# A change to a kernel

A Trainium2 kernel in raw Bass. Each change is traced through the code before it is run; then its result is given, and at the end why.

## The inputs

From the reference program:

~~~python
kernel_name = 'mk_xattn_ffn_d2_seqx_r4_3a98b7'
~~~

The reference program's inputs, by name, type and shape:

~~~text
x: float32 [4, 512, 512]
ctx_2048: float32 [4, 512, 512]
mask_BxS2_bk0: bool [4, 512]
L0_ffn_gate_w: float32 [1408, 512]
L0_ffn_up_w: float32 [1408, 512]
L0_ffn_down_w: float32 [512, 1408]
L0_ffn_gate_s: float32 [1408]
L0_ffn_up_s: float32 [1408]
L0_ffn_down_s: float32 [512]
L1_ffn_w_gate: float32 [2048, 512]
L1_ffn_w_up: float32 [2048, 512]
L1_ffn_w_down: float32 [512, 2048]
~~~

## The kernel

This version passes the check below. Parts that the changes do not touch are left out, as marked.

~~~python
import concourse.bass as bass
from concourse import mybir
from contextlib import ExitStack
T, D, B, S2 = 2048, 512, 4, 512
I0, I1 = 1408, 2048
P = 128
NT = T // P
TPB = NT // B
KD = D // P
C0, C1 = I0 // P, I1 // P
PAIRS = NT // 2
FP8_MAX, ACT_FLOOR, W_FLOOR = 448.0, 1e-4, 1e-6
Q_EPS, LN_EPS = 1e-5, 1e-5
HALF_OFFSET = 1536.0
ROUND_HALF = 2.0 ** 23 + 0x6600
ROUND_E4M3 = 1.5 * 2.0 ** 20
E4M3_LEAST = 2.0 ** -6
EXPONENT = 0x7F800000
MASKED = -1e30
ISQ_D, ISQ_I1 = float(D) ** -0.5, float(I1) ** -0.5
SM_SCALE = float(D) ** -0.5
def fused_blocks(nc, x, ctx_t, ctx_n, mask, gate_t, up_t, down_t, gate_s, up_s, down_s,
                 wg_t, wu_t, wd_t, had512, had128, eye, half, out):
    fp32, bf16, fp16 = mybir.dt.float32, mybir.dt.bfloat16, mybir.dt.float16
    i32, u8 = mybir.dt.int32, mybir.dt.uint8
    ALU = mybir.AluOpType
    ACT = mybir.ActivationFunctionType
    AX = mybir.AxisListType
    RMAX, RADD = bass.bass_isa.ReduceOp.max, bass.bass_isa.ReduceOp.add
    with ExitStack() as ctx:
        def sb(name, shape, dt=fp32):
            return ctx.enter_context(nc.sbuf_tensor(name, shape, dt))
        def sem(name):
            return ctx.enter_context(nc.semaphore(name))
        X = sb("X", [P, NT, D])
        H512 = sb("H512", [P, KD, D], fp16)
        H128 = sb("H128", [P, P])
        I32 = sb("I32", [P, P])
        I16 = sb("I16", [P, P], fp16)
        mhalf = sb("mhalf", [P, 1])
        bn, mv, carrier, ve, rstd = {}, {}, {}, {}, {}
        for r in ("a", "b"):
            bn[r], mv[r], carrier[r] = sb("bn_" + r, [P, 2, 6]), sb("mv_" + r, [P, 2, 2]), sb("carrier_" + r, [P, 2])
# ... lines 44 to 65 left out
        KB = 256
        arena = sb("arena", [P, 161 * KB])
        def cut(kb, words, dt=fp32):
            a = arena[:, int(kb * KB):int(kb * KB) + words]
            return a if dt == fp32 else a.bitcast(dt)
# ... lines 71 to 102 left out
        c_xT = [cut(4 + 2 * u, 512).rearrange("p (k m) -> p k m", k=KD) for u in range(2)]
        c_p = [cut(8 + 2 * u, 512) for u in range(2)]
        c_pT = [cut(12 + 2 * u, 512).rearrange("p (k m) -> p k m", k=KD) for u in range(2)]
        HA = [cut(82 + 8 * u, 2048) for u in range(2)]
        HB = cut(98, 2048)
        HC = [cut(106 + 8 * u, 2048) for u in range(2)]
        hT = cut(122, 2048).rearrange("p (c m) -> p c m", c=C1)
        Y = cut(130, 2048)
        yr = cut(138, 2048)
        yrh = yr.bitcast(fp16).rearrange("p (c m t) -> p c m t", m=P, t=2)
        HD = cut(0, 2048)
        HL = [cut(34 + 8 * u, 2048) for u in range(2)]
        yqT = cut(150, 1024, bf16).rearrange("p (c m) -> p c m", c=C1)
# ... lines 116 to 126 left out
        ps = ctx.enter_context(nc.psum_tensor("ps", [P, 8, 512], fp32))
        def bank(i):
            return ps[:, i, :]
        def bank4(i):
            return ps[:, i, :].rearrange("p (k m) -> p k m", k=4)
        x_in = [sem(f"x_in{e}") for e in range(B)]
        x0_in = [sem("x_in_tile0"), sem("x_in_tile1")]
        cT0_in = [sem(f"cT_in0_{b}") for b in range(KD)]
        cT_in, const_in, row_in, had_in = [sem(f"cT_in{e}") for e in range(B)], sem("const_in"), sem("row_in"), sem("had_in")
# ... lines 136 to 153 left out
        ctx2_in = sem("ctx2_in")
        c_xn_r, c_tp, c_xT_r, c_sc, c_neg, c_p_r, c_ptp, c_pT_r, c_ro, c_norm, c_add = (
            sem("c_" + n) for n in ("xn_ready", "transposed", "xT_ready", "scores", "neg_max", "probs", "probs_transposed", "pT_ready", "readout", "norm", "added"))
        d_xn_r, d_tp, d_xh_r, d_xl_r, d_f, d_fsm, d_fr, d_qtp, d_qT_r, d_gu, d_sil_r, d_h_r = (
            sem("d_" + n) for n in ("xn_ready", "transposed", "xh_ready", "xl_ready", "fwht", "front_smalls", "front_rounded", "q_transposed", "qT_ready", "gate_up", "silu", "hidden"))
        d_bf0, d_bfp, d_bfl = sem("d_butterfly_first"), sem("d_butterfly_pool"), sem("d_butterfly_last_tile")
        d_htp, d_hT_r, d_y, d_Y_r, d_ysm, d_yr, d_yqtp, d_yqT_r, d_dn, d_add = (
            sem("d_" + n) for n in ("h_transposed", "hT_ready", "y_product", "Y_ready", "y_smalls", "y_rounded", "yq_transposed", "yqT_ready", "down", "added"))
        out_done = sem("out_done")
        x_v = x.rearrange("(t p) d -> p t d", p=P)
        out_v = out.rearrange("(t p) d -> p t d", p=P)
        def tile_of(t, j):
            return t[:, bass.ds(j, 1), :].rearrange("p a d -> p (a d)")
        def wait(eng, s, v):
            if not isinstance(v, int) or v > 0:
                eng.wait_ge(s, v)
        def tiles(eng, body, lead, lag, start=None, stop=None):
            first = lag + 2 + lag % 2
            end = NT - lead - (NT - lead) % 2
            for k in range(-lead if start is None else start, first):
                body(k, k % 2)
            with eng.Fori(first // 2, end // 2) as pair:
                for u in range(2):
                    body(2 * pair + u, u)
            for k in range(end, NT + lag if stop is None else stop):
                body(k, k % 2)
        def blocks(t, e):
            return t[:, e, :, :].rearrange("p k (n m) -> p (k n) m", m=P)
        def spread(t, e):
            return t[:, e, :].unsqueeze(2).to_broadcast([P, 16, P])
        def at(k, n):
            return isinstance(k, int) and k == n
        def turn_bank(j, n):
            return n % 2 + (0 if at(j, NT - 2) or at(j, NT - 1) else 6)
        def yq_bank(j, n):
            return n + (2 if at(j, NT - 3) or at(j, NT - 2) or at(j, NT - 1) else 6)
        def y_bank(j, n):
            return n - 2 if at(j, NT - 1) and n >= 2 else 6 + n % 2
        def down_bank(j):
            return 4 if at(j, NT - 3) or at(j, NT - 1) else 5
        def front_bank(j, i):
            return i if at(j, 0) else 4 + i
        def on(j):
            return not isinstance(j, int) or 0 <= j < NT
        block = ctx.enter_context(nc.Block())
        w1_src = [w.rearrange("(k p) i -> p k i", p=P) for w in (wg_t, wu_t)] + [wd_t.rearrange("(c p) n -> p c n", p=P)]
        def w1_chunk(n):
            if n < 8:
                return w1_src[n // 4][:, n % 4, :]
            return w1_src[2][:, 4 * (n - 8):4 * (n - 8) + 4, :]
        @block.sync
        def _(sp):
            def ctx_load(e):
                if e >= 2:
                    sp.wait_ge(wdq_r, KD * (e - 1))
                sp.dma_start(ctxT[:, e % 2, :, :], ctx_t[e].rearrange("(k p) m -> p k m", p=P)).then_inc(cT_in[e], 16)
            def x_load(e):
                sp.dma_start(X[:, TPB * e:TPB * e + TPB, :], x_v[:, TPB * e:TPB * e + TPB, :]).then_inc(x_in[e], 16)
            sp.dma_start(X[:, 0, :], x_v[:, 0, :]).then_inc(x0_in[0], 16)
            for dst, src in ((mhalf[:, :], half), (I32[:, :], eye)):
                sp.dma_start(dst, src).then_inc(const_in, 16)
            sp.dma_start(X[:, 1, :], x_v[:, 1, :]).then_inc(x0_in[1], 16)
            sp.dma_start(ctxT[:, 0, 3, :], ctx_t[0][3 * P:4 * P, :]).then_inc(cT0_in[3], 16)
            sp.dma_start(X[:, 2:4, :], x_v[:, 2:4, :]).then_inc(x_in[0], 16)
            for dst, src in ((gs[:, :], gate_s), (us[:, :], up_s), (ds_row[:, :], down_s), (cut(156, 512).bitcast(i32)[0:1, :], mask)):
                sp.dma_start(dst, src).then_inc(row_in, 16)
            sp.wait_ge(gu_in, 32)
            ctx_load(1)
            x_load(1)
            for dst, src in ((H128[:, :], had128), (H512[:, :, :], had512.rearrange("(k p) m -> p k m", p=P))):
                sp.dma_start(dst, src).then_inc(had_in, 16)
            x_load(2)
            x_load(3)
            def w1a_load(k):
                if k >= 2:
                    sp.wait_ge(w1a_done, 3 * (k - 1))
                for i in range(2):
                    sp.dma_start(w1a[k % 2][:, i, :], w1_src[i][:, k // 4, D * (k % 4):D * (k % 4) + D]).then_inc(w1a_in[k % 2], 16)
                sp.dma_start(w1a[k % 2][:, 2, :], w1_src[2][:, k, :]).then_inc(w1a_in[k % 2], 16)
            for k in range(NT):
                if k == 2:
# ... lines 235 to 237 left out
                w1a_load(k)
            sp.wait_ge(mask_r, 2)
            sp.wait_ge(ds_ps, 1)
            sp.wait_ge(a_add, NT)
            for e in range(B):
                if e:
                    sp.wait_ge(ctx2_in, 32 * e)
                for t, src in enumerate((ctx_t, ctx_n)):
                    sp.dma_start(ctxs[:, B - 1 - e, t, :, :], src[e].rearrange("(k p) m -> p k m", p=P)).then_inc(ctx2_in, 16)
            sp.wait_ge(w1a_done, 3 * NT)
            sp.wait_ge(b_add, NT)
            for n in range(12):
                if n >= 2:
                    sp.wait_ge(w1_done, n - 1)
                sp.dma_start(w1raw[n % 2], w1_chunk(n)).then_inc(w1_in[n % 2], 16)
            for j in range(NT):
                sp.wait_ge(d_add, j + 1)
                sp.dma_start(out_v[:, j, :], X[:, j, :]).then_inc(out_done, 16)
            sp.wait_ge(out_done, 16 * NT)
        @block.gpsimd
        def _(pool):
            def root(g, j, u):
                r = room[g]
                pool.wait_ge(st_step[g], 4 * j + 4)
                nc.gpsimd.tensor_tensor(rstd[r][:, u, :], ve[r][:, u, :], mhalf[:, :], ALU.pow).then_inc(st_rstd[g], 1)
            def context_add(e, b):
                pool.wait_ge(c_grid, 8 * e + (8 if e else 2 * b + 2))
                nc.gpsimd.tensor_tensor(wdq[:, e % 2, b, :], wdq[:, e % 2, b, :], ctxT[:, e % 2, b, :], ALU.add).then_inc(c_pround, 1)
            def context_subtract(e, b, n):
                pool.wait_ge(c_pround, n)
                nc.gpsimd.tensor_tensor(wdq[:, e % 2, b, :], wdq[:, e % 2, b, :], ctxT[:, e % 2, b, :], ALU.subtract).then_inc(c_pround, 1)
# ... lines 269 to 305 left out
            tiles(pool, lambda k, u: on(k) and root("c", k, u), 0, 0)
            def first_tile_subtract(s):
                if s == 0:
                    pool.wait_ge(d_bf0, 2)
                else:
                    pool.wait_ge(d_bfp, 2 * s)
                src, dst = ((HB, HA[0]), (HA[0], HD), (HD, HC[0]))[s]
                a, b = (t.rearrange("p (a t w) -> p a t w", t=2, w=2 * P << s) for t in (src, dst))
                nc.gpsimd.tensor_tensor(b[:, :, 1, :], a[:, :, 0, :], a[:, :, 1, :], ALU.subtract).then_inc(d_bfp, 1)
            def pool_stages(j, u):
                pool.wait_ge(d_bf0, 2 * j + 2)
                for s, (src, dst) in enumerate(((HB, HA[u]), (HA[u], HD), (HD, HC[u]))):
                    if s:
                        pool.wait_ge(d_bfp, 6 * j + 2 * s)
                    else:
                        wait(pool, d_bfp, 6 * j)
                    if s == 2:
                        wait(pool, d_htp, 4 * j - 4)
                    a, b = (t.rearrange("p (a t w) -> p a t w", t=2, w=2 * P << s) for t in (src, dst))
                    nc.gpsimd.tensor_tensor(b[:, :, 0, :], a[:, :, 0, :], a[:, :, 1, :], ALU.add).then_inc(d_bfp, 1)
                    nc.gpsimd.tensor_tensor(b[:, :, 1, :], a[:, :, 0, :], a[:, :, 1, :], ALU.subtract).then_inc(d_bfp, 1)
            def d_body(k, u):
                if at(k, 1):
                    first_tile_subtract(0)
                if on(k + 2):
                    root("d", k + 2, u)
                if at(k, 1):
                    first_tile_subtract(1)
                    first_tile_subtract(2)
                elif on(k - 1):
                    pool_stages(k - 1, 1 - u)
            tiles(pool, d_body, 2, 1, stop=NT)
        def half_bank(i):
            return ps[:, i, :].bitcast(fp16).rearrange("p (c m) -> p c m", c=8)
        qT_bank = ps[:, 4, 0:256].bitcast(fp16).rearrange("p (k m) -> p k m", k=KD)
        @block.scalar
        def _(act):
            def context_scaled(e, b):
# ... lines 344 to 346 left out
                for n in range(4):
                    last = nc.scalar.activation(wdq[:, e % 2, b, n * P:n * P + P], ctxT[:, e % 2, b, n * P:n * P + P], ACT.Copy,
                                                scale=cinv[:, e, 4 * b + n:4 * b + n + 1])
                last.then_inc(c_scaled, 1)
            def first_context_back(b):
                if b == 1:
                    act.wait_ge(c_pround, 2)
                else:
                    act.wait_ge(c_round, 2 * b + 2 if b == 0 else 2 * b)
                for n in range(4):
                    last = nc.scalar.activation(wdq[:, 0, b, n * P:n * P + P], wdq[:, 0, b, n * P:n * P + P], ACT.Copy,
                                                scale=csd[:, 0, 4 * b + n:4 * b + n + 1])
                last.then_inc(wdq_r, 1)
            def a_scale(j):
                u = j % 2
# ... lines 362 to 373 left out
            def a_evac(j):
                act.wait_ge(a_tp, j + 1)
                wait(act, a_mm, j - 1)
                nc.scalar.activation(a_xT[j % 2], bank4(4), ACT.Copy).then_inc(a_xT_r, 1)
            def weight_sums(k):
                if k >= NT:
# ... lines 380 to 481 left out
            def d_high(j):
                act.wait_ge(d_tp, j + 1)
                wait(act, d_f, j)
                nc.scalar.activation(d_xh, bank4(front_bank(j, 0)), ACT.Copy).then_inc(d_xh_r, 1)
            def d_round(j, w):
                act.wait_ge(d_fsm, 6 * j + 6)
                wait(act, d_qtp, j)
                nc.scalar.activation(d_r, bank(front_bank(j, 1)), ACT.Copy, bias=ROUND_HALF,
                                     scale=f_sm[:, w, 3:4]).then_inc(d_fr, 1)
            def d_turned(j, w):
                act.wait_ge(d_qtp, j + 1)
                wait(act, d_gu, 4 * j - 4)
                nc.scalar.activation(d_qT[w], qT_bank, ACT.Copy, bias=-HALF_OFFSET).then_inc(d_qT_r, 1)
            tiles(act, c_body, 1, 1)
            def d_silu(k, u, n):
                i = 4 * k + n
                act.wait_ge(d_gu, i + 1)
                wait(act, d_h_r, i - 1)
                nc.scalar.activation(d_sil[n % 2], bank(2 * (n % 2)), ACT.Silu, scale=f_sm[:, u, 4:5]).then_inc(d_sil_r, 1)
            def y_round(j, u, i):
                if i == 0:
                    act.wait_ge(d_ysm, 9 * j + 9)
                    wait(act, d_yqtp, 2 * j)
                nc.scalar.activation(yr[:, 1024 * i:1024 * i + 1024], Y[:, 1024 * i:1024 * i + 1024], ACT.Copy,
                                     bias=ROUND_HALF, scale=y_sm[:, u, 7:8]).then_inc(d_yr, 1)
            def h_evac(j, n):
                act.wait_ge(d_htp, 4 * j + n + 1)
                if n == 0:
                    wait(act, d_y, 4 * j)
                nc.scalar.activation(hT[:, 4 * n:4 * n + 4, :], bank4(turn_bank(j, n)), ACT.Copy).then_inc(d_hT_r, 1)
            def y_evac(j, n):
                act.wait_ge(d_y, 4 * j + n + 1)
                if n == 0:
                    wait(act, d_yr, 2 * j)
                nc.scalar.activation(Y[:, D * n:D * n + D], bank(6 + n % 2), ACT.Copy).then_inc(d_Y_r, 1)
            def yq_evac(j, n):
                act.wait_ge(d_yqtp, 2 * j + n + 1)
                if n == 0:
                    wait(act, d_dn, j)
                nc.scalar.activation(yqT[:, 8 * n:8 * n + 8, :], half_bank(yq_bank(j, n)), ACT.Copy,
                                     bias=-HALF_OFFSET).then_inc(d_yqT_r, 1)
# ... lines 523 to 525 left out
                    act.wait_ge(d_yqtp, 2 * NT - 2)
                nc.scalar.activation(yr[:, D * n:D * n + D], bank(y_bank(NT - 1, n)), ACT.Copy,
                                     bias=ROUND_HALF, scale=y_sm[:, 1, 7:8]).then_inc(d_yr, 1)
            def d_body(k, u):
                w = 1 - u
                front, mid, back, out_part = on(k + 1), on(k), on(k - 2), on(k - 3)
                if front:
                    d_high(k + 1)
                if out_part:
                    y_round(k - 3, w, 0)
                if mid:
                    d_silu(k, u, 0)
                if out_part:
                    y_round(k - 3, w, 1)
                if back:
                    h_evac(k - 2, 0)
                    h_evac(k - 2, 1)
                if mid:
                    d_silu(k, u, 1)
                if back:
                    h_evac(k - 2, 2)
                    h_evac(k - 2, 3)
                if out_part:
                    yq_evac(k - 3, 0)
                    yq_evac(k - 3, 1)
                if at(k, 0):
                    d_silu(0, 0, 2)
                if front:
                    d_round(k + 1, w)
                if at(k, 0):
                    d_silu(0, 0, 3)
                elif mid:
                    d_silu(k, u, 2)
                if back:
                    for n in range(4):
                        y_evac(k - 2, n)
                if front:
                    d_turned(k + 1, w)
                if mid and not at(k, 0):
                    d_silu(k, u, 3)
            def d_drain():
                y_round(12, 0, 0)
                d_silu(15, 1, 0)
                y_round(12, 0, 1)
                d_silu(15, 1, 1)
                for n in range(4):
                    h_evac(13, n)
                d_silu(15, 1, 2)
                yq_evac(12, 0)
                yq_evac(12, 1)
                d_silu(15, 1, 3)
                for n in range(4):
                    y_evac(13, n)
                y_round(13, 1, 0)
                y_round(13, 1, 1)
                h_evac(14, 0)
                h_evac(14, 1)
                yq_evac(13, 0)
                h_evac(14, 2)
                h_evac(14, 3)
                yq_evac(13, 1)
                for n in range(4):
                    y_evac(14, n)
                for n in range(4):
                    h_evac(15, n)
                y_round(14, 0, 0)
                y_round(14, 0, 1)
                yq_evac(14, 0)
                yq_evac(14, 1)
                for n in range(4):
                    last_round(n)
                yq_evac(15, 0)
                yq_evac(15, 1)
# ... lines 599 to 601 left out
        def _(dve):
            V = nc.vector
            def stats(g, j, u):
                s, r = st_step[g], room[g]
                wait(dve, s, 4 * j - 4)
                wait(dve, st_rstd[g], j - 1)
                V.bn_stats(bn[r][:, u, :], tile_of(X, j)).then_inc(s, 1)
                dve.wait_ge(s, 4 * j + 1)
                V.memset(carrier[r][:, u:u + 1], 0.0).then_inc(s, 1)
                V.bn_aggr(mv[r][:, u, :], bn[r][:, u, :]).then_inc(s, 1)
                dve.wait_ge(s, 4 * j + 3)
                V.tensor_scalar(ve[r][:, u, :], mv[r][:, u, 1:2], LN_EPS, None, ALU.add).then_inc(s, 1)
            def norm(g, j, u, dst, ready):
                r = room[g]
                dve.wait_ge(st_rstd[g], j + 1)
                V.tensor_scalar(dst, tile_of(X, j), mv[r][:, u, 0:1], rstd[r][:, u, :], ALU.subtract, ALU.mult).then_inc(ready, 1)
            def first_context_max(b):
                dve.wait_ge(cT0_in[b], 16)
                V.tensor_reduce(cmx[:, 0, 4 * b:4 * b + 4], ctxT[:, 0, b, :].rearrange("p (n m) -> p n m", m=P), AX.X, ALU.max,
                                apply_absolute_value=True).then_inc(c_amax0, 1)
            def context_max(e):
                dve.wait_ge(cT_in[e], 16)
                V.tensor_reduce(cmx[:, e, :], blocks(ctxT, e % 2), AX.X, ALU.max, apply_absolute_value=True).then_inc(c_amax, 1)
# ... lines 625 to 678 left out
            def a_residual(j):
                dve.wait_ge(a_mm, j + 1)
                V.tensor_tensor(tile_of(X, j), tile_of(X, j), bank(5), ALU.add).then_inc(a_add, 1)
            def b_stats(j):
                dve.wait_ge(a_add, j + 1)
                stats("b", j, j % 2)
            def b_norm(j):
                wait(dve, b_tp, j - 3)
                norm("b", j, j % 2, b_xn[j % 4], b_xn_r)
# ... lines 688 to 854 left out
            def front_scales(j, u):
                n = 6 * j
                c = [f_sm[:, u, i:i + 1] for i in range(6)]
                dve.wait_ge(d_f, j + 1)
                wait(dve, d_h_r, 4 * j - 4)
                wait(dve, d_fr, j - 1)
                V.tensor_reduce(c[0], bank(front_bank(j, 1)), AX.X, ALU.max, apply_absolute_value=True).then_inc(d_fsm, 1)
                dve.wait_ge(d_fsm, n + 1)
                V.tensor_scalar(c[1], c[0], ISQ_D, Q_EPS, ALU.mult, ALU.max).then_inc(d_fsm, 1)
                dve.wait_ge(d_fsm, n + 2)
                V.reciprocal(c[2], c[1]).then_inc(d_fsm, 1)
                V.tensor_scalar(c[4], c[1], 1.0 / 127.0, wscale[:, 0:1], ALU.mult, ALU.mult).then_inc(d_fsm, 1)
                V.tensor_scalar(c[5], c[1], 1.0 / 127.0, wscale[:, 1:2], ALU.mult, ALU.mult).then_inc(d_fsm, 1)
                dve.wait_ge(d_fsm, n + 3)
                V.tensor_scalar(c[3], c[2], 127.0 * ISQ_D, None, ALU.mult).then_inc(d_fsm, 1)
            def d_low(j):
                dve.wait_ge(d_xh_r, j + 1)
                V.tensor_tensor(d_xl, bank4(front_bank(j, 0)), d_xh, ALU.subtract).then_inc(d_xl_r, 1)
# ... lines 873 to 881 left out
            def d_hidden(k, u, n):
                i = 4 * k + n
                dve.wait_ge(d_sil_r, i + 1)
                if n == 0:
                    wait(dve, d_bfp, 6 * k - 8)
                V.scalar_tensor_tensor(HA[u][:, D * n:D * n + D], bank(2 * (n % 2) + 1), f_sm[:, u, 5:6], d_sil[n % 2],
                                       ALU.mult, ALU.mult).then_inc(d_h_r, 1)
            def first_stage(j, u):
                dve.wait_ge(d_h_r, 4 * j + 4)
                wait(dve, d_bfp, 6 * j - 4)
                a, b = (t.rearrange("p (a t w) -> p a t w", t=2, w=P) for t in (HA[u], HB))
                V.tensor_tensor(b[:, :, 0, :], a[:, :, 0, :], a[:, :, 1, :], ALU.add).then_inc(d_bf0, 1)
                V.tensor_tensor(b[:, :, 1, :], a[:, :, 0, :], a[:, :, 1, :], ALU.subtract).then_inc(d_bf0, 1)
            def last_butterfly(s):
                if s == 0:
                    dve.wait_ge(d_h_r, 4 * NT)
                else:
                    dve.wait_ge(d_bfl, 2 * s)
                if s == 3:
                    dve.wait_ge(d_htp, 4 * NT - 8)
                src, dst = ((HA[1], HL[0]), (HL[0], HL[1]), (HL[1], HL[0]), (HL[0], HC[1]))[s]
                a, b = (t.rearrange("p (a t w) -> p a t w", t=2, w=P << s) for t in (src, dst))
                V.tensor_tensor(b[:, :, 0, :], a[:, :, 0, :], a[:, :, 1, :], ALU.add).then_inc(d_bfl, 1)
                V.tensor_tensor(b[:, :, 1, :], a[:, :, 0, :], a[:, :, 1, :], ALU.subtract).then_inc(d_bfl, 1)
            def back_max(j, u, i):
                if i == 0:
                    wait(dve, d_add, j - (3 if at(j, 15) or at(j, 14) or at(j, 13) else 1))
                if at(j, NT - 1):
                    dve.wait_ge(d_y, 4 * j + i + 1)
                    y = bank(y_bank(j, i))
                else:
                    dve.wait_ge(d_Y_r, 4 * j + i + 1)
                    y = Y[:, D * i:D * i + D]
                V.tensor_reduce(y_sm[:, u, i:i + 1], y, AX.X, ALU.max, apply_absolute_value=True).then_inc(d_ysm, 1)
            def back_scales(j, u):
                n = 9 * j
                c = [y_sm[:, u, i:i + 1] for i in range(9)]
                dve.wait_ge(d_ysm, n + 4)
                V.tensor_reduce(c[4], y_sm[:, u, 0:4], AX.X, ALU.max).then_inc(d_ysm, 1)
                dve.wait_ge(d_ysm, n + 5)
                V.tensor_scalar(c[5], c[4], ISQ_I1, Q_EPS, ALU.mult, ALU.max).then_inc(d_ysm, 1)
                dve.wait_ge(d_ysm, n + 6)
                V.reciprocal(c[6], c[5]).then_inc(d_ysm, 1)
                V.tensor_scalar(c[8], c[5], 1.0 / 127.0, wscale[:, 2:3], ALU.mult, ALU.mult).then_inc(d_ysm, 1)
                dve.wait_ge(d_ysm, n + 8)
                V.tensor_scalar(c[7], c[6], 127.0 * ISQ_I1, None, ALU.mult).then_inc(d_ysm, 1)
            def first_tile_add(s):
                if s == 0:
                    dve.wait_ge(d_bf0, 2)
                else:
                    dve.wait_ge(d_bfp, 2 * s)
                src, dst = ((HB, HA[0]), (HA[0], HD), (HD, HC[0]))[s]
                a, b = (t.rearrange("p (a t w) -> p a t w", t=2, w=2 * P << s) for t in (src, dst))
                V.tensor_tensor(b[:, :, 0, :], a[:, :, 0, :], a[:, :, 1, :], ALU.add).then_inc(d_bfp, 1)
            def d_residual(j, u):
                dve.wait_ge(d_dn, j + 1)
                V.scalar_tensor_tensor(tile_of(X, j), bank(down_bank(j)), y_sm[:, u, 8:9], tile_of(X, j),
                                       ALU.mult, ALU.add).then_inc(d_add, 1)
            def d_body(k, u):
                w = 1 - u
                front, mid, bfly, back, out_part = on(k + 1), on(k), on(k - 1), on(k - 2), on(k - 3)
                if at(k, 1):
                    first_stage(0, 0)
                    first_tile_add(0)
                if on(k + 2):
                    stats("d", k + 2, u)
                if front:
                    d_low(k + 1)
                if mid:
                    d_hidden(k, u, 0)
                if on(k + 2):
                    wait(dve, d_tp, k + 1)
                    norm("d", k + 2, u, d_xn[u], d_xn_r)
                if at(k, 1):
                    first_tile_add(1)
                elif bfly:
                    first_stage(k - 1, w)
                if mid:
                    d_hidden(k, u, 1)
                if at(k, 0):
                    d_hidden(k, u, 2)
                if front:
                    front_scales(k + 1, w)
                if at(k, 1):
                    first_tile_add(2)
                if mid:
                    d_hidden(k, u, 3 if at(k, 0) else 2)
                if back:
                    back_max(k - 2, u, 0)
                    back_max(k - 2, u, 1)
                if out_part:
                    d_residual(k - 3, w)
                if back:
                    back_max(k - 2, u, 2)
                    back_max(k - 2, u, 3)
                    back_scales(k - 2, u)
                if mid and not at(k, 0):
                    d_hidden(k, u, 3)
            def d_drain():
                first_stage(14, 0)
                for n in range(4):
                    d_hidden(15, 1, n)
                for n in range(4):
                    back_max(13, 1, n)
                back_scales(13, 1)
                last_butterfly(0)
                last_butterfly(1)
                d_residual(12, 0)
                last_butterfly(2)
                last_butterfly(3)
                back_max(14, 0, 0)
                back_max(14, 0, 1)
                d_residual(13, 1)
                back_max(14, 0, 2)
                back_max(14, 0, 3)
                back_scales(14, 0)
                for n in range(4):
                    back_max(15, 1, n)
                back_scales(15, 1)
                d_residual(14, 0)
                d_residual(15, 1)
            tiles(dve, d_body, 2, 3, 0, NT - 1)
            d_drain()
        @block.tensor
        def _(pe):
            M = nc.tensor.matmul
            def transposes(dst, src, eye_sb, done):
                for b in range(KD):
                    last = nc.tensor.transpose(dst[:, b, :], src[:, b * P:b * P + P], eye_sb)
                last.then_inc(done, 1)
            def a_turn(j):
                pe.wait_ge(a_xdq_r, 4 * j + 4)
                wait(pe, a_xT_r, j)
                transposes(bank4(4), a_xdq[j % 2], I32[:, :], a_tp)
            def a_product(j):
# ... lines 1017 to 1019 left out
                for b in range(KD):
                    if e == 0 or j % 4 == 0:
                        pe.wait_ge(wdq_r, KD * e + b + 1)
                    last = M(bank(5), a_xT[u][:, b, :], wdq[:, e % 2, b, :], start=(b == 0), stop=(b == KD - 1))
                last.then_inc(a_mm, 1)
            def max_turn(e):
                if e == 0:
# ... lines 1027 to 1030 left out
            def max_spread(e):
                pe.wait_ge(c_top, 2 * e + 2)
                M(ps[:, 2, 256:272], ones[:, :], cmx_diag[:, e, :], start=True, stop=True).then_inc(c_all, 1)
            def b_turn(j):
                pe.wait_ge(b_xn_r, j + 1)
# ... lines 1036 to 1091 left out
            def c_body(k, u):
# ... lines 1093 to 1101 left out
                if on(k):
# ... lines 1103 to 1107 left out
                    for b in range(KD):
                        last = M(bank(2 + u), c_xT[u][:, b, :],
                                 ctxs[:, bass.ds(B - 1 - e, 1), 0, b, :].rearrange("p a m -> p (a m)"), start=False, stop=(b == KD - 1))
                    last.then_inc(c_sc, 1)
                if at(k, NT - 2):
                    d_turn(0, 0)
# ... lines 1114 to 1119 left out
                if on(k - 1):
# ... lines 1121 to 1123 left out
                    for b in range(KD):
                        last = M(bank(6 + w), c_pT[w][:, b, :],
                                 ctxs[:, bass.ds(B - 1 - e, 1), 1, b, :].rearrange("p a m -> p (a m)"), start=(b == 0), stop=(b == KD - 1))
                    last.then_inc(c_ro, 1)
            def d_turn(j, u):
                pe.wait_ge(d_xn_r, j + 1)
                wait(pe, d_qT_r, j)
                transposes(bank4(front_bank(j, 0)), d_xn[u], I32[:, :], d_tp)
            def d_front(j):
                pe.wait_ge(d_xl_r, j + 1)
                wait(pe, d_add, j - 4)
                if at(j, 0):
                    pe.wait_ge(had_in, 32)
                for b in range(KD):
                    for part in (d_xh, d_xl):
                        last = M(bank(front_bank(j, 1)), part[:, b, :], H512[:, b, :],
                                 start=(b == 0 and part is d_xh), stop=(b == KD - 1 and part is d_xl))
                last.then_inc(d_f, 1)
            def q_turn(j):
                pe.wait_ge(d_fr, j + 1)
                for b in range(KD):
                    last = nc.tensor.transpose(qT_bank[:, b, :], drh[:, b, :, 0], I16[:, :])
                last.then_inc(d_qtp, 1)
            def gate_up(k, u, n):
                if n == 0:
                    pe.wait_ge(d_qT_r, k + 1)
                wait(pe, d_h_r, 4 * k + n - 1)
                for i, W in enumerate((Wg, Wu)):
                    for b in range(KD):
                        last = M(bank(2 * (n % 2) + i), d_qT[u][:, b, :], W[:, b, D * n:D * n + D],
                                 start=(b == 0), stop=(b == KD - 1))
                last.then_inc(d_gu, 1)
            pe.wait_ge(const_in, 32)
            pe.wait_ge(eye16, 1)
# ... lines 1158 to 1160 left out
            pe.wait_ge(row_in, 64)
            M(bank(7), one_f, ds_row[:, :], start=True, stop=True).then_inc(ds_ps, 1)
            a_turn(0)
            a_turn(1)
# ... lines 1165 to 1174 left out
            def h_turn(j, u, n):
                if at(j, 0) and n == 0:
                    pe.wait_ge(c_add, NT)
                if at(j, NT - 1):
                    pe.wait_ge(d_bfl, 7 + n // 2)
                elif n == 0:
                    pe.wait_ge(d_bfp, 6 * j + (6 if at(j, 0) else 5))
                elif n == 2:
                    pe.wait_ge(d_bfp, 6 * j + 6)
                if at(j, NT - 2):
                    pe.wait_ge(d_h_r, 4 * NT - 1)
                elif at(j, NT - 1):
                    pe.wait_ge(d_hT_r, 4 * j)
                elif n == 0:
                    wait(pe, d_Y_r, 4 * j)
                if n >= 2:
                    pe.wait_ge(d_hT_r, 4 * j + n - 1)
                transposes(bank4(turn_bank(j, n)), HC[u][:, D * n:D * n + D], I32[:, :], d_htp)
            def h_last_bits(j, n):
                if n == 0:
                    pe.wait_ge(d_hT_r, 4 * j + 4)
                    if at(j, NT - 2) or at(j, NT - 1):
                        pe.wait_ge(d_Y_r, 4 * j)
                    else:
                        wait(pe, d_yqT_r, 2 * j)
                if n >= 2 and not at(j, NT - 1):
                    pe.wait_ge(d_Y_r, 4 * j + n - 1)
                for b in range(4):
                    last = M(bank(y_bank(j, n))[:, b * P:b * P + P], hT[:, 4 * n + b, :], H128[:, :], start=True, stop=True)
                last.then_inc(d_y, 1)
            def yq_turn(j):
                if at(j, NT - 3):
                    pe.wait_ge(d_h_r, 4 * NT)
                elif at(j, NT - 2) or at(j, NT - 1):
                    pe.wait_ge(d_yqT_r, 2 * j)
                for n in range(2):
                    pe.wait_ge(d_yr, 2 * j + n + 1 if not at(j, NT - 1) else 2 * j + 2 * n + 2)
                    for b in range(8):
                        last = nc.tensor.transpose(half_bank(yq_bank(j, n))[:, b, :], yrh[:, 8 * n + b, :, 0], I16[:, :])
                    last.then_inc(d_yqtp, 1)
            def down(j):
                if at(j, NT - 2) or at(j, NT - 1):
                    pe.wait_ge(d_add, j - 1)
                for c in range(C1):
                    if c % 8 == 0:
                        pe.wait_ge(d_yqT_r, 2 * j + c // 8 + 1)
                    last = M(bank(down_bank(j)), yqT[:, c, :], Wd[:, c, :], start=(c == 0), stop=(c == C1 - 1))
                last.then_inc(d_dn, 1)
            def d_body(k, u):
                w = 1 - u
                front, mid, back, out_part = on(k + 1), on(k), on(k - 2), on(k - 3)
                j = k - 3
                if front:
                    d_turn(k + 1, w)
                if mid and not at(k, 0):
                    gate_up(k, u, 0)
                if back:
                    h_turn(k - 2, u, 0)
                    h_turn(k - 2, u, 1)
                if mid:
                    gate_up(k, u, 1)
                if back:
                    h_turn(k - 2, u, 2)
                    h_turn(k - 2, u, 3)
                if at(k, 0):
                    gate_up(k, u, 2)
                if front:
                    d_front(k + 1)
                if out_part:
                    pe.wait_ge(d_hT_r, 4 * j + 8)
                    wait(pe, d_Y_r, 4 * j + 4)
                    yq_turn(j)
                if mid:
                    gate_up(k, u, 3 if at(k, 0) else 2)
                if back:
                    h_last_bits(k - 2, 0)
                    h_last_bits(k - 2, 1)
                if out_part:
                    pe.wait_ge(d_fr, k + 2)
                    down(j)
                if back:
                    h_last_bits(k - 2, 2)
                    h_last_bits(k - 2, 3)
                if front:
                    q_turn(k + 1)
                if mid and not at(k, 0):
                    gate_up(k, u, 3)
            def d_drain():
                gate_up(15, 1, 0)
                gate_up(15, 1, 1)
                for n in range(4):
                    h_turn(13, 1, n)
                gate_up(15, 1, 2)
                pe.wait_ge(d_hT_r, 56)
                yq_turn(12)
                gate_up(15, 1, 3)
                for n in range(4):
                    h_last_bits(13, n)
                pe.wait_ge(d_add, 12)
                down(12)
                h_turn(14, 0, 0)
                h_turn(14, 0, 1)
                yq_turn(13)
                h_turn(14, 0, 2)
                h_turn(14, 0, 3)
                h_last_bits(14, 0)
                h_last_bits(14, 1)
                down(13)
                h_last_bits(14, 2)
                h_last_bits(14, 3)
                for n in range(4):
                    h_turn(15, 1, n)
                for n in range(4):
                    h_last_bits(15, n)
                yq_turn(14)
                down(14)
                yq_turn(15)
                down(15)
            tiles(pe, d_body, 1, 3, 0, NT - 1)
            d_drain()
def kernel(x, ctx_2048, mask_BxS2_bk0, L0_ffn_gate_w, L0_ffn_up_w, L0_ffn_down_w, L0_ffn_gate_s, L0_ffn_up_s,
# ... lines 1296 to 1302 left out
    arrays = {
# ... lines 1304 to 1311 left out
        "up_s": np.ascontiguousarray(np.asarray(L0_ffn_up_s).reshape(C0, P).T),
        "down_s": np.ascontiguousarray(L0_ffn_down_s).reshape(1, D),
        "wg_t": np.ascontiguousarray(np.asarray(L1_ffn_w_gate).T),
        "wu_t": np.ascontiguousarray(np.asarray(L1_ffn_w_up).T),
        "wd_t": np.ascontiguousarray(np.asarray(L1_ffn_w_down).T),
        "had512": h.astype(np.float16),
        "had128": np.ascontiguousarray(h[:P, :P]),
        "eye": np.eye(P, dtype=np.float32),
        "half": np.full((P, 1), -0.5, np.float32),
    }
    nc = bacc.Bacc("TRN2", target_bir_lowering=False, num_devices=1)
    args = [nc.dram_tensor(f"in_{n}", a.shape, mybir.dt.from_np(a.dtype), kind="ExternalInput").ap() for n, a in arrays.items()]
    out = nc.dram_tensor("out_x", (T, D), mybir.dt.float32, kind="ExternalOutput").ap()
# ... lines 1325 to 1328 left out
~~~

## The check

Each version is built for the chip and then run in the instruction-level simulator with its race detector on. The run must end, and the outputs must be finite and agree with the reference within bounds. A version can fail by a data race, a semaphore race, a deadlock, NaN or inf, wrong values, a read of memory that it has not written, or a refusal by the build. The simulator fills memory that was never written with NaN and refuses most reads of bytes that still belong to an earlier tile.

## Change 1, to the kernel above

~~~diff
--- before.py
+++ after.py
@@ -20,7 +20,7 @@
 ISQ_D, ISQ_I1 = float(D) ** -0.5, float(I1) ** -0.5
 SM_SCALE = float(D) ** -0.5
 def fused_blocks(nc, x, ctx_t, ctx_n, mask, gate_t, up_t, down_t, gate_s, up_s, down_s,
-                 wg_t, wu_t, wd_t, had512, had128, eye, half, out):
+                 wg_t, wu_t, wd_t, had512, eye, half, out):
     fp32, bf16, fp16 = mybir.dt.float32, mybir.dt.bfloat16, mybir.dt.float16
     i32, u8 = mybir.dt.int32, mybir.dt.uint8
     ALU = mybir.AluOpType
@@ -34,7 +34,6 @@
             return ctx.enter_context(nc.semaphore(name))
         X = sb("X", [P, NT, D])
         H512 = sb("H512", [P, KD, D], fp16)
-        H128 = sb("H128", [P, P])
         I32 = sb("I32", [P, P])
         I16 = sb("I16", [P, P], fp16)
         mhalf = sb("mhalf", [P, 1])
@@ -106,7 +105,8 @@
         HA = [cut(82 + 8 * u, 2048) for u in range(2)]
         HB = cut(98, 2048)
         HC = [cut(106 + 8 * u, 2048) for u in range(2)]
-        hT = cut(122, 2048).rearrange("p (c m) -> p c m", c=C1)
+        hTh = cut(122, 1024, fp16).rearrange("p (c m) -> p c m", c=C1)
+        hTl = cut(126, 1024, fp16).rearrange("p (c m) -> p c m", c=C1)
         Y = cut(130, 2048)
         yr = cut(138, 2048)
         yrh = yr.bitcast(fp16).rearrange("p (c m t) -> p c m t", m=P, t=2)
@@ -157,6 +157,7 @@
         d_xn_r, d_tp, d_xh_r, d_xl_r, d_f, d_fsm, d_fr, d_qtp, d_qT_r, d_gu, d_sil_r, d_h_r = (
             sem("d_" + n) for n in ("xn_ready", "transposed", "xh_ready", "xl_ready", "fwht", "front_smalls", "front_rounded", "q_transposed", "qT_ready", "gate_up", "silu", "hidden"))
         d_bf0, d_bfp, d_bfl = sem("d_butterfly_first"), sem("d_butterfly_pool"), sem("d_butterfly_last_tile")
+        d_hl_r = sem("d_hT_low")
         d_htp, d_hT_r, d_y, d_Y_r, d_ysm, d_yr, d_yqtp, d_yqT_r, d_dn, d_add = (
             sem("d_" + n) for n in ("h_transposed", "hT_ready", "y_product", "Y_ready", "y_smalls", "y_rounded", "yq_transposed", "yqT_ready", "down", "added"))
         out_done = sem("out_done")
@@ -220,8 +221,7 @@
             sp.wait_ge(gu_in, 32)
             ctx_load(1)
             x_load(1)
-            for dst, src in ((H128[:, :], had128), (H512[:, :, :], had512.rearrange("(k p) m -> p k m", p=P))):
-                sp.dma_start(dst, src).then_inc(had_in, 16)
+            sp.dma_start(H512[:, :, :], had512.rearrange("(k p) m -> p k m", p=P)).then_inc(had_in, 16)
             x_load(2)
             x_load(3)
             def w1a_load(k):
@@ -326,14 +326,12 @@
                     nc.gpsimd.tensor_tensor(b[:, :, 1, :], a[:, :, 0, :], a[:, :, 1, :], ALU.subtract).then_inc(d_bfp, 1)
             def d_body(k, u):
                 if at(k, 1):
-                    first_tile_subtract(0)
+                    for s in range(3):
+                        first_tile_subtract(s)
+                elif on(k - 1):
+                    pool_stages(k - 1, 1 - u)
                 if on(k + 2):
                     root("d", k + 2, u)
-                if at(k, 1):
-                    first_tile_subtract(1)
-                    first_tile_subtract(2)
-                elif on(k - 1):
-                    pool_stages(k - 1, 1 - u)
             tiles(pool, d_body, 2, 1, stop=NT)
         def half_bank(i):
             return ps[:, i, :].bitcast(fp16).rearrange("p (c m) -> p c m", c=8)
@@ -508,7 +506,7 @@
                 act.wait_ge(d_htp, 4 * j + n + 1)
                 if n == 0:
                     wait(act, d_y, 4 * j)
-                nc.scalar.activation(hT[:, 4 * n:4 * n + 4, :], bank4(turn_bank(j, n)), ACT.Copy).then_inc(d_hT_r, 1)
+                nc.scalar.activation(hTh[:, 4 * n:4 * n + 4, :], bank4(turn_bank(j, n)), ACT.Copy).then_inc(d_hT_r, 1)
             def y_evac(j, n):
                 act.wait_ge(d_y, 4 * j + n + 1)
                 if n == 0:
@@ -529,48 +527,50 @@
             def d_body(k, u):
                 w = 1 - u
                 front, mid, back, out_part = on(k + 1), on(k), on(k - 2), on(k - 3)
+                if out_part:
+                    y_evac(k - 3, 2)
+                    y_evac(k - 3, 3)
+                if mid:
+                    d_silu(k, u, 0)
                 if front:
                     d_high(k + 1)
-                if out_part:
-                    y_round(k - 3, w, 0)
-                if mid:
-                    d_silu(k, u, 0)
-                if out_part:
-                    y_round(k - 3, w, 1)
                 if back:
                     h_evac(k - 2, 0)
                     h_evac(k - 2, 1)
                 if mid:
                     d_silu(k, u, 1)
+                if out_part:
+                    y_round(k - 3, w, 0)
+                    y_round(k - 3, w, 1)
                 if back:
                     h_evac(k - 2, 2)
                     h_evac(k - 2, 3)
+                if front:
+                    d_round(k + 1, w)
+                if mid:
+                    d_silu(k, u, 2)
                 if out_part:
                     yq_evac(k - 3, 0)
                     yq_evac(k - 3, 1)
-                if at(k, 0):
-                    d_silu(0, 0, 2)
-                if front:
-                    d_round(k + 1, w)
-                if at(k, 0):
-                    d_silu(0, 0, 3)
-                elif mid:
-                    d_silu(k, u, 2)
-                if back:
-                    for n in range(4):
-                        y_evac(k - 2, n)
+                if mid:
+                    d_silu(k, u, 3)
                 if front:
                     d_turned(k + 1, w)
-                if mid and not at(k, 0):
-                    d_silu(k, u, 3)
+                if back:
+                    y_evac(k - 2, 0)
+                    y_evac(k - 2, 1)
             def d_drain():
+                y_evac(12, 2)
+                y_evac(12, 3)
+                d_silu(15, 1, 0)
+                d_silu(15, 1, 1)
+                h_evac(13, 0)
+                h_evac(13, 1)
                 y_round(12, 0, 0)
-                d_silu(15, 1, 0)
                 y_round(12, 0, 1)
-                d_silu(15, 1, 1)
-                for n in range(4):
-                    h_evac(13, n)
                 d_silu(15, 1, 2)
+                h_evac(13, 2)
+                h_evac(13, 3)
                 yq_evac(12, 0)
                 yq_evac(12, 1)
                 d_silu(15, 1, 3)
@@ -937,64 +937,88 @@
                 dve.wait_ge(d_dn, j + 1)
                 V.scalar_tensor_tensor(tile_of(X, j), bank(down_bank(j)), y_sm[:, u, 8:9], tile_of(X, j),
                                        ALU.mult, ALU.add).then_inc(d_add, 1)
+            def h_rest(j, n):
+                dve.wait_ge(d_hT_r, 4 * j + n + 1)
+                if n == 0:
+                    wait(dve, d_y, 4 * j)
+                V.tensor_tensor(hTl[:, 4 * n:4 * n + 4, :], bank4(turn_bank(j, n)), hTh[:, 4 * n:4 * n + 4, :],
+                                ALU.subtract).then_inc(d_hl_r, 1)
             def d_body(k, u):
                 w = 1 - u
-                front, mid, bfly, back, out_part = on(k + 1), on(k), on(k - 1), on(k - 2), on(k - 3)
+                front, mid, back, out_part = on(k + 1), on(k), on(k - 2), on(k - 3)
+                if out_part:
+                    back_max(k - 3, w, 2)
+                    back_max(k - 3, w, 3)
+                    back_scales(k - 3, w)
+                if mid:
+                    d_hidden(k, u, 0)
+                if front:
+                    d_low(k + 1)
                 if at(k, 1):
-                    first_stage(0, 0)
-                    first_tile_add(0)
+                    first_tile_add(1)
+                if back:
+                    h_rest(k - 2, 0)
+                    h_rest(k - 2, 1)
+                if mid:
+                    d_hidden(k, u, 1)
+                if at(k, 1):
+                    first_tile_add(2)
+                if front:
+                    front_scales(k + 1, w)
+                if back:
+                    h_rest(k - 2, 2)
+                    h_rest(k - 2, 3)
+                if mid:
+                    d_hidden(k, u, 2)
                 if on(k + 2):
                     stats("d", k + 2, u)
-                if front:
-                    d_low(k + 1)
                 if mid:
-                    d_hidden(k, u, 0)
+                    d_hidden(k, u, 3)
+                    first_stage(k, u)
+                if at(k, 0):
+                    first_tile_add(0)
                 if on(k + 2):
                     wait(dve, d_tp, k + 1)
                     norm("d", k + 2, u, d_xn[u], d_xn_r)
-                if at(k, 1):
-                    first_tile_add(1)
-                elif bfly:
-                    first_stage(k - 1, w)
-                if mid:
-                    d_hidden(k, u, 1)
-                if at(k, 0):
-                    d_hidden(k, u, 2)
-                if front:
-                    front_scales(k + 1, w)
-                if at(k, 1):
-                    first_tile_add(2)
-                if mid:
-                    d_hidden(k, u, 3 if at(k, 0) else 2)
                 if back:
                     back_max(k - 2, u, 0)
                     back_max(k - 2, u, 1)
                 if out_part:
                     d_residual(k - 3, w)
-                if back:
-                    back_max(k - 2, u, 2)
-                    back_max(k - 2, u, 3)
-                    back_scales(k - 2, u)
-                if mid and not at(k, 0):
-                    d_hidden(k, u, 3)
             def d_drain():
-                first_stage(14, 0)
-                for n in range(4):
-                    d_hidden(15, 1, n)
+                back_max(12, 0, 2)
+                back_max(12, 0, 3)
+                back_scales(12, 0)
+                d_hidden(15, 1, 0)
+                d_hidden(15, 1, 1)
+                h_rest(13, 0)
+                h_rest(13, 1)
+                d_hidden(15, 1, 2)
+                h_rest(13, 2)
+                h_rest(13, 3)
+                d_hidden(15, 1, 3)
                 for n in range(4):
                     back_max(13, 1, n)
                 back_scales(13, 1)
                 last_butterfly(0)
                 last_butterfly(1)
                 d_residual(12, 0)
+                h_rest(14, 0)
+                h_rest(14, 1)
                 last_butterfly(2)
+                h_rest(14, 2)
+                h_rest(14, 3)
                 last_butterfly(3)
                 back_max(14, 0, 0)
                 back_max(14, 0, 1)
                 d_residual(13, 1)
                 back_max(14, 0, 2)
                 back_max(14, 0, 3)
+                h_rest(15, 0)
+                h_rest(15, 1)
                 back_scales(14, 0)
+                h_rest(15, 2)
+                h_rest(15, 3)
                 for n in range(4):
                     back_max(15, 1, n)
                 back_scales(15, 1)
@@ -1133,7 +1157,7 @@
                 pe.wait_ge(d_xl_r, j + 1)
                 wait(pe, d_add, j - 4)
                 if at(j, 0):
-                    pe.wait_ge(had_in, 32)
+                    pe.wait_ge(had_in, 16)
                 for b in range(KD):
                     for part in (d_xh, d_xl):
                         last = M(bank(front_bank(j, 1)), part[:, b, :], H512[:, b, :],
@@ -1184,15 +1208,15 @@
                 if at(j, NT - 2):
                     pe.wait_ge(d_h_r, 4 * NT - 1)
                 elif at(j, NT - 1):
-                    pe.wait_ge(d_hT_r, 4 * j)
+                    pe.wait_ge(d_hl_r, 4 * j)
                 elif n == 0:
                     wait(pe, d_Y_r, 4 * j)
                 if n >= 2:
-                    pe.wait_ge(d_hT_r, 4 * j + n - 1)
+                    pe.wait_ge(d_hl_r, 4 * j + n - 1)
                 transposes(bank4(turn_bank(j, n)), HC[u][:, D * n:D * n + D], I32[:, :], d_htp)
             def h_last_bits(j, n):
+                pe.wait_ge(d_hl_r, 4 * j + (n + 1 if at(j, NT - 2) or at(j, NT - 1) else min(n + 3, 4)))
                 if n == 0:
-                    pe.wait_ge(d_hT_r, 4 * j + 4)
                     if at(j, NT - 2) or at(j, NT - 1):
                         pe.wait_ge(d_Y_r, 4 * j)
                     else:
@@ -1200,7 +1224,9 @@
                 if n >= 2 and not at(j, NT - 1):
                     pe.wait_ge(d_Y_r, 4 * j + n - 1)
                 for b in range(4):
-                    last = M(bank(y_bank(j, n))[:, b * P:b * P + P], hT[:, 4 * n + b, :], H128[:, :], start=True, stop=True)
+                    for part in (hTh, hTl):
+                        last = M(bank(y_bank(j, n))[:, b * P:b * P + P], part[:, 4 * n + b, :], H512[:, 0, 0:P],
+                                 start=(part is hTh), stop=(part is hTl))
                 last.then_inc(d_y, 1)
             def yq_turn(j):
                 if at(j, NT - 3):
@@ -1224,48 +1250,46 @@
                 w = 1 - u
                 front, mid, back, out_part = on(k + 1), on(k), on(k - 2), on(k - 3)
                 j = k - 3
+                if mid and not at(k, 0):
+                    gate_up(k, u, 0)
                 if front:
                     d_turn(k + 1, w)
-                if mid and not at(k, 0):
-                    gate_up(k, u, 0)
                 if back:
                     h_turn(k - 2, u, 0)
                     h_turn(k - 2, u, 1)
                 if mid:
                     gate_up(k, u, 1)
+                if front:
+                    d_front(k + 1)
                 if back:
                     h_turn(k - 2, u, 2)
                     h_turn(k - 2, u, 3)
-                if at(k, 0):
+                if mid:
                     gate_up(k, u, 2)
-                if front:
-                    d_front(k + 1)
                 if out_part:
-                    pe.wait_ge(d_hT_r, 4 * j + 8)
-                    wait(pe, d_Y_r, 4 * j + 4)
+                    pe.wait_ge(d_hl_r, 4 * j + 8)
                     yq_turn(j)
                 if mid:
-                    gate_up(k, u, 3 if at(k, 0) else 2)
+                    gate_up(k, u, 3)
+                if front:
+                    q_turn(k + 1)
                 if back:
                     h_last_bits(k - 2, 0)
                     h_last_bits(k - 2, 1)
                 if out_part:
-                    pe.wait_ge(d_fr, k + 2)
                     down(j)
                 if back:
                     h_last_bits(k - 2, 2)
                     h_last_bits(k - 2, 3)
-                if front:
-                    q_turn(k + 1)
-                if mid and not at(k, 0):
-                    gate_up(k, u, 3)
             def d_drain():
                 gate_up(15, 1, 0)
                 gate_up(15, 1, 1)
-                for n in range(4):
-                    h_turn(13, 1, n)
+                h_turn(13, 1, 0)
+                h_turn(13, 1, 1)
                 gate_up(15, 1, 2)
-                pe.wait_ge(d_hT_r, 56)
+                h_turn(13, 1, 2)
+                h_turn(13, 1, 3)
+                pe.wait_ge(d_hl_r, 56)
                 yq_turn(12)
                 gate_up(15, 1, 3)
                 for n in range(4):
@@ -1315,7 +1339,6 @@
         "wu_t": np.ascontiguousarray(np.asarray(L1_ffn_w_up).T),
         "wd_t": np.ascontiguousarray(np.asarray(L1_ffn_w_down).T),
         "had512": h.astype(np.float16),
-        "had128": np.ascontiguousarray(h[:P, :P]),
         "eye": np.eye(P, dtype=np.float32),
         "half": np.full((P, 1), -0.5, np.float32),
     }
~~~

### Trace

1. The diff in order:
- The `had128` input, the `H128` tensor and its DMA go, and the `had_in` wait drops from 32 to 16.
- `hT` (8 KiB at 122) becomes `hTh` at 122 and `hTl` at 126, both fp16.
- Semaphore `d_hl_r` is new.
- Pool: the butterfly stages now precede `root(k+2)`.
- ScalarE: `h_evac` writes `hTh`; `d_body` is reordered, with `y_evac` 2 and 3 deferred one trip; the drain changes.
- VectorE: `h_rest` is new (bank 6/7 or 0/1 minus `hTh`, into `hTl`). `first_stage(k)` moves into trip k, `back_max` 2/3 and `back_scales` move to the next trip, and the drain changes.
- TensorE: turn waits move to `d_hl_r`, `h_last_bits` takes two fp16 passes against `H512[:, 0, 0:P]`, `d_body` and the drain are reordered, and the waits `d_fr, k + 2` and `d_Y_r, 4 * j + 4` go.

2. Storage. `cut(122, 1024, fp16)` is 1024 words, or 4 KiB and 2048 fp16 elements, viewed as 16 x 128. `hTl` covers 126 to 130, and `Y` starts at 130. There is no overlap.

3. Constant. `H512` is loaded as `(k p) m`, so `[:, 0, 0:P]` is rows 0-127 and columns 0-127 of `h`, the same numbers as `h[:P, :P]`. One DMA gives `had_in` 16, which meets the new wait. `d_front(0)` waits for it, long before `h_last_bits(0)`. Other users of `H128` or `had_in` in omitted lines cannot be seen.

4. Operands. `h_rest` has one PSUM input and one SBUF fp16 input, with an SBUF output, all [P,4,128]. The Trainium skill's PSUM page allows VectorE one PSUM tensor input. The matmul takes fp16 on both sides. For each b, `hTh` starts and `hTl` stops. The next `start` clears bits for the bank, not data, and the previous group is closed. The sum is right.

5. Does fp16 lose the result? The high part plus its remainder keeps about 22 bits, as `d_xh`/`d_xl` do. Hidden values at their true scale after four butterfly stages should stay far below the fp16 maximum. Very small values lose some low bits to subnormals. A few int8 rounding flips are conceivable, but nothing large.

6. TensorE, middle trip k=8: gate_up(8,0), d_turn(9), h_turn(6,0..1), gate_up(8,1), d_front(9), h_turn(6,2..3), gate_up(8,2), yq_turn(5), gate_up(8,3), q_turn(9), h_last_bits(6,0..1), down(5), h_last_bits(6,2..3).
`h_turn(6,0)` waits `d_Y_r` 24, which is y_evac(5,3) at the start of ScalarE's trip 8. Banks 6 and 7 are then free. `h_turn(6,2)` waits `d_hl_r` 25, meaning h_rest(6,0) has read bank 6, and that followed h_evac. `h_turn(6,3)` waits 26 for bank 7.

7. The removed `d_Y_r, 4*j+4` before yq_turn(5) is 24, the same value h_turn(6,0) already awaited. `d_hl_r` 28 shows banks 6/7 fully read. The removed `d_fr, k+2` (10) is awaited by q_turn(9), now ahead of down(5). Bank 5 is therefore read by both front_scales and d_round before down overwrites it. d_front(9) waits `d_add` 5, so residual(4) has read down(4).

8. `h_last_bits(6,0)` waits `d_hl_r` 27 and `d_yqT_r` 12; n=1 waits 28. At j=0 there is no yq_turn in between, so is 3 enough for bank 6? h_rest(0,2) is the last reader of bank 6, and h_rest(0,3) reads bank 7, covered by 4 at n=1. Closed by `min(n + 3, 4)`.

9. Buffer reuse. h_evac and h_rest at n=0 wait `d_y` 24, so both halves of the previous tile are consumed. y_evac(6,0) waits `d_yr` 12, and y_round(5) waited `d_ysm` 54, so all maxima of `Y` were taken. The later back_max(5,2..3) precedes that chain.

10. Is there a cycle in trip 8? VectorE runs back_max(5,2..3), scales, hidden0, low(9), h_rest 0/1, hidden1, front_scales(9), h_rest 2/3, hidden2, stats, hidden3. ScalarE runs y_evac(5,2..3), silu0, high(9), h_evac 0/1, silu1, y_round(5), h_evac 2/3, d_round(9), silu2, yq_evac(5), silu3, turned(9), y_evac(6,0..1).
d_front needs low(9), which needs silu0 and high(9). h_evac 2 needs h_turn 2, which needs h_rest 0. yq_turn needs h_rest 3 and y_round, both earlier. gate_up(8,3) needs hidden1. h_last_bits(6,2) needs y_evac(6,0), which follows turned(9), whose q_turn(9) was issued earlier. No cycle.

11. Pool. Its body k=8 runs pool_stages(7), waiting `d_bf0` 16 from first_stage(7) in trip 7 and `d_htp` 24 from h_turn(5). Then root(10) awaits stats(10). norm(10) is the later consumer. first_stage(8) waits `d_bfp` 44, so HB was read by tile 7's stage 0. hidden(8,0) waits 40, covering tile 6's reads of HA[0]. The order holds.

12. First trips. At k=0 VectorE does stats(2), hidden3, first_stage(0), first_tile_add(0), norm(2). Pool runs root(2), then subtracts 0-2 at k=1. `d_bfp` reaches 2 only with both stage-0 halves, since each stage 1 waits 2; likewise 4. No increment can stand in for another. first_stage(1) waits 2. HD shares `c_xT`, but its first write follows hidden(0,3), so gate_up(0,3) and all TensorE context work are behind it. HB's earlier occupant is in omitted lines; the write moves only across norm(2).

13. Drain. h_turn(13,0) needs `d_Y_r` 52: y_evac(12,3) opens ScalarE's drain. yq_turn(12) waits 56 on `d_hl_r`; h_rest(13,3) precedes hidden(15,3). h_turn(14,0) uses banks 0/1 after `d_h_r` 63. h_turn(14,2) waits 57: h_rest(14,0) follows residual(12), whose down(12) is earlier on TensorE. h_last_bits(14,n) waits 57+n.

14. h_turn(15,0) needs `d_bfl` 7 and `d_hl_r` 60; last_butterfly(3) follows h_rest(14,3). h_turn(15,2) needs 61: h_rest(15,0) follows back_max(14,3) and residual(13), served by y_evac(14,3) and down(13). h_last_bits(15,2) writes bank 0 after 63, so h_rest(15,2) has read it; n=3 writes bank 1 after 64. first_stage(14) left the drain but runs in trip 14, and Pool's k=15 consumes it. `last_round` is partly omitted and unchanged.

15. Weighing: no fault was traced. The riskiest access is h_last_bits(15,2) writing bank 0 while `h_rest` may still read it, closed by `d_hl_r, 4 * j + (n + 1 ...)`. What remains is the unseen HB occupant and fp16 rounding. The forecast is a pass.

Verdict before the run: it passes the check (chance of passing: 85 in 100).

### Result

The version passed the check.

## Why change 1 passed

A near version failed with a data race:

~~~text
PsumBankConflict: PSUM bank conflict (core 0): PE WRITE(ps) and the earlier DVE READ(ps) both use PSUM bank 6, partitions 0-31, and nothing orders them: the earlier instruction is DVE instruction #846 and engine PE is only synchronized with DVE instructions through #845.
Prior Instruction I-3903 : DVE TensorTensor wait:S[d_hT_ready]>=3 out=[dt.float16@arena_set+65536:[[82432, 128], [1, 512]]] in=[dt.float32@ps_set+3072:[[4096, 128], [1, 512]], dt.float16@arena_set+63488:[[82432, 128], [1, 512]]] op=AluOpType.subtract  update:S[d_hT_low]++1
[cut]
~~~

From that version to this one:

~~~diff
--- before.py
+++ after.py
@@ -1216,5 +1216,5 @@
                 transposes(bank4(turn_bank(j, n)), HC[u][:, D * n:D * n + D], I32[:, :], d_htp)
             def h_last_bits(j, n):
-                pe.wait_ge(d_hl_r, 4 * j + n + 1)
+                pe.wait_ge(d_hl_r, 4 * j + (n + 1 if at(j, NT - 2) or at(j, NT - 1) else min(n + 3, 4)))
                 if n == 0:
                     if at(j, NT - 2) or at(j, NT - 1):
~~~

The tightest place is bank 6 at the first tile. `y_bank(0, 0)` and `turn_bank(0, 2)` both give 6, so the first product of `h_last_bits(0, 0)` overwrites the bank that `h_rest(0, 2)` still reads. In the near version the wait `4 * j + n + 1` is 1, met by `h_rest(0, 0)`. The message shows the pair: a DVE subtract waiting `d_hT_ready` >= 3 (j=0, n=2), reading ps at element 3072, which is bank 6, against a PE write. PE is synchronized only through DVE #845, likely the last instruction of `front_scales(3)`, reached by way of `q_turn(3)`.

The passing line asks for `min(n + 3, 4)`: 3 at n=0 covers the bank 6 reader, 4 at n=1 covers `h_rest(0, 3)` on bank 7. From trip 3 on, `pe.wait_ge(d_hl_r, 4 * j + 8)` before `yq_turn` already waits for all four `h_rest` of tile k-2, so trip 2 is the exposed one. The drain does the same for tile 13 with 56. For tiles 14 and 15, n+1 is enough: tile 14 turns through banks 0 and 1 and multiplies into 6 and 7, and tile 15's products in banks 0 and 1 wait for 63 and 64.

The rule is the PSUM page's: two engines on one bank and quadrant need a semaphore between them. The message applies it.

On a chip. No chip run of this version is shown, and a pass in the simulator leaves that open.

The trace in hindsight. The forecast was right. Step 8 decided it: it singled out j=0, where no `yq_turn` stands in between, asked whether 3 is enough for bank 6, and closed it with `min(n + 3, 4)`. The near version fails exactly there. Step 15 ranks `h_last_bits(15,2)` as riskiest instead; that access is also ordered, by 63. Step 5 guesses the size of the hidden values; the pass settles that they are accurate enough for this check's inputs. Step 12 leaves the earlier occupant of HB to omitted lines and step 14 leaves `last_round` there; the pass shows no conflict in the simulator for either.

To carry over. When a second engine starts reading a PSUM bank that a later matmul reuses, match each write's wait to the last reader of that bank, not to the operand it consumes, and check the first trips separately, where a steady-state wait that covers it does not yet run.
